# A change to a kernel

A Trainium2 kernel in raw Bass. Each change is traced through the code before it is run; then its result is given, and at the end why.

## The inputs

From the reference program:

~~~python
kernel_name = 'mk_adaln_ffn_d1_seqx_r8_30df48'
_drawn_inputs = setup_inputs
def setup_inputs(seed: int=0):
    np.random.seed(seed)
    _w = jnp.asarray
    def _rec_inputs():
        import jax
        import jax.numpy as jnp
        _rk = jax.random.key(seed)
        x = -7.109e-05 + 0.9999 * jax.random.normal(jax.random.fold_in(_rk, 1), (8, 128, 512), jnp.float32)
        _lenS = 128 - jax.random.randint(jax.random.fold_in(_rk, 7), (8,), 0, max(1, 128 // 4) + 1, jnp.int32)
        _lenS2 = 128 - jax.random.randint(jax.random.fold_in(_rk, 8), (8,), 0, max(1, 128 // 4) + 1, jnp.int32)
        itok_B_0_15 = jax.random.randint(jax.random.fold_in(_rk, 11), (8,), 0, 16, jnp.int32)
        return (x, itok_B_0_15)
    x, itok_B_0_15 = _rec_inputs()
    def _L0_cond_setup():
        import jax, jax.numpy as jnp
        import numpy as np
        SCALING = 16.0 / 16
        key = jax.random.key(seed)
        k1, k2, k3, k4, k5 = jax.random.split(key, 5)
        B, S, D_IN, D_OUT, R, N_ADPT = (8, 256, 512, 512, 16, 16)
        x = jax.random.normal(k1, (B, S, D_IN), dtype=jnp.float32)
        adapter_indices = jax.random.randint(k2, (B,), 0, N_ADPT, dtype=jnp.int32)
        W = jax.random.normal(k3, (D_IN, D_OUT), dtype=jnp.float32) * 0.02
        lora_A = jax.random.normal(k4, (N_ADPT, D_IN, R), dtype=jnp.float32) * 0.02
        lora_B = jax.random.normal(k5, (N_ADPT, R, D_OUT), dtype=jnp.float32) * 0.02
        return {'x': x, 'adapter_indices': adapter_indices, 'W': W, 'lora_A': lora_A, 'lora_B': lora_B}
    _L0_cond_all = _L0_cond_setup()
    _L0_cond_in = {k: v for k, v in _L0_cond_all.items() if k in ('W', 'lora_A', 'lora_B')}
    del _L0_cond_all
    def _L0_ffn_setup():
        import jax, jax.numpy as jnp
        import numpy as np
        BATCH, TOK, DIM, OUT = (4, 256, 512, 512)
        E, R, TOP_K = (8, 16, 2)
        SCALING = 16.0 / R
        key = jax.random.key(seed)
        ks = jax.random.split(key, 6)
        return {'x': jax.random.normal(ks[0], (BATCH, TOK, DIM), dtype=jnp.float32), 'W_base': jax.random.normal(ks[1], (OUT, DIM), dtype=jnp.float32) / np.sqrt(DIM), 'b_base': jax.random.normal(ks[2], (OUT,), dtype=jnp.float32) * 0.01, 'W_gate': jax.random.normal(ks[3], (E, DIM), dtype=jnp.float32) * 0.01, 'A': jax.random.normal(ks[4], (E, R, DIM), dtype=jnp.float32) / np.sqrt(DIM), 'B': jax.random.normal(ks[5], (OUT, OUT // OUT * R * 0 + R), dtype=jnp.float32)[None].repeat(E, 0) * 0.0 + jax.random.normal(ks[5], (E, OUT, R), dtype=jnp.float32) * 0.02}
    _L0_ffn_all = _L0_ffn_setup()
    _L0_ffn_in = {k: v for k, v in _L0_ffn_all.items() if k in ('W_base', 'b_base', 'W_gate', 'A', 'B')}
    del _L0_ffn_all
    return {'x': x, 'itok_B_0_15': itok_B_0_15, 'L0_cond_W': _L0_cond_in['W'], 'L0_cond_lora_A': _L0_cond_in['lora_A'], 'L0_cond_lora_B': _L0_cond_in['lora_B'], 'L0_ffn_W_base': _L0_ffn_in['W_base'], 'L0_ffn_b_base': _L0_ffn_in['b_base'], 'L0_ffn_W_gate': _L0_ffn_in['W_gate'], 'L0_ffn_A': _L0_ffn_in['A'], 'L0_ffn_B': _L0_ffn_in['B']}
def setup_inputs(seed=0):
    import zlib
    import numpy as np
    out = dict(_drawn_inputs(seed))
    spreads = {}
    factors = {'L0_ffn_b_base': 6.242, 'L0_ffn_W_gate': 7.537}
    for name, (base, spread) in spreads.items():
        noise = np.random.default_rng([zlib.crc32(name.encode()), seed]).standard_normal(out[name].shape)
        drawn = base * np.exp(spread * noise) if base else spread * noise
        out[name] = jnp.asarray(drawn.astype(out[name].dtype))
    for name, factor in factors.items():
        out[name] = (out[name] * factor).astype(out[name].dtype)
    return out
~~~

## The kernel

This version passes the check below.

~~~python
from contextlib import ExitStack
import concourse.bass as bass
from concourse import mybir
F32 = mybir.dt.float32
F32R = mybir.dt.float32r
U32 = mybir.dt.uint32
ALU = mybir.AluOpType
ACT = mybir.ActivationFunctionType
P = 128
NT = 8
D = 512
KC = D // P
R = 16
NA = 16
E = 8
ER = E * R
GH = E + ER
WIDE = GH + D
HALF = D // 2
LEFT = GH + HALF
OWN = R + LEFT
TOP = 2
PAIRS = NT // 2
Q = 64
ONES = 3 * R
ROWS = ONES + 2
COLS = Q + ROWS
FIRST = D - P
WARM_UPS = 24
X_EARLY = 4
DMA = 16
def adaln_ffn_kernel(nc, x_t, itok, fold_in, lora, ffn_b, bias, out):
    ctx = ExitStack()
    with ctx:
        def sb(name, shape, dt=F32):
            return ctx.enter_context(nc.sbuf_tensor(name, shape, dt))
        def sem(name):
            return ctx.enter_context(nc.semaphore(name))
        w_raw = sb("w_raw", [P, KC, D + WIDE])
        lora_raw = sb("lora_raw", [P, NT, 2 * KC * R])
        x_raw = sb("x_raw", [P, NT, KC, P])
        ffn_b_raw = sb("ffn_b_raw", [P, D])
        bias_raw = sb("bias_raw", [1, D])
        wt_hi = sb("wt_hi", [P, KC, D], F32R)
        wt_lo = sb("wt_lo", [P, KC, D], F32R)
        wg_hi = sb("wg_hi", [P, KC, WIDE], F32R)
        wg_lo = sb("wg_lo", [P, KC, WIDE], F32R)
        lb_hi = sb("lb_hi", [P, KC, 2, PAIRS, R], F32R)
        lb_lo = sb("lb_lo", [P, KC, 2, PAIRS, R], F32R)
        x_hi = sb("x_hi", [P, NT, KC, P], F32R)
        x_lo = sb("x_lo", [P, NT, KC, P], F32R)
        ffn_b_hi = sb("ffn_b_hi", [P, D], F32R)
        ffn_b_lo = sb("ffn_b_lo", [P, D], F32R)
        bias_hi = sb("bias_hi", [1, D], F32R)
        bias_lo = sb("bias_lo", [1, D], F32R)
        cl_hi = sb("cl_hi", [P, KC, OWN + R], F32R)
        cl_lo = sb("cl_lo", [P, KC, OWN + R], F32R)
        cr_hi = sb("cr_hi", [P, KC, HALF], F32R)
        cr_lo = sb("cr_lo", [P, KC, HALF], F32R)
        bw_hi = sb("bw_hi", [P, WIDE], F32R)
        bw_lo = sb("bw_lo", [P, WIDE], F32R)
        bw_rows = sb("bw_rows", [P, 2, PAIRS, WIDE], F32R)
        xa_rows = sb("xa_rows", [P, 2, P])
        xa_t = sb("xa_t", [P, 2, P], F32R)
        top_val = sb("top_val", [P, 2, 8])
        top_idx = sb("top_idx", [P, 2, 8], U32)
        top_diff = sb("top_diff", [P, 2, TOP])
        top_exp = sb("top_exp", [P, 2, TOP])
        top_sum = sb("top_sum", [P, 2, 1])
        top_rcp = sb("top_rcp", [P, 2, 1])
        onehot = sb("onehot", [P, 2, TOP, E])
        weighted = sb("weighted", [P, 2, TOP, E])
        route = sb("route", [P, 2, E])
        hw = sb("hw", [P, 2, ER])
        hw_hi = sb("hw_hi", [P, 2, P], F32R)
        hw_lo = sb("hw_lo", [P, 2, P], F32R)
        y_out = sb("y_out", [P, NT, D])
        table_warm = sb("table_warm", [P, 1])
        ident = sb("ident", [P, P])
        expert_id = sb("expert_id", [P, E])
        bank = [ctx.enter_context(nc.psum_tensor(f"bank{i}", [P, 512], F32)) for i in range(8)]
        left_bank = bank[0:3] + bank[7:8]
        right_bank = bank[4:6]
        t1_bank, t2_bank = bank[3], bank[6]
        bwl_bank, bwr_bank = bank[6], bank[7]
        w_first_loaded = sem("w_first_loaded")
        wa_loaded = [sem(f"wa_loaded{m}") for m in range(KC)]
        wb_loaded = [sem(f"wb_loaded{m}") for m in range(KC)]
        x_loaded = [sem(f"x_loaded{t}") for t in range(NT)]
        lora_loaded, ffn_b_loaded, bias_loaded = sem("lora_loaded"), sem("ffn_b_loaded"), sem("bias_loaded")
        ident_zero, ident_ready, const_ready = (
            sem("ident_zero"), sem("ident_ready"), sem("const_ready"))
        w_hi_done, w_lo_done = sem("w_hi_done"), sem("w_lo_done")
        gh0_hi_done, gh0_lo_done = sem("gh0_hi_done"), sem("gh0_lo_done")
        lb_hi_done, lb_lo_done = sem("lb_hi_done"), sem("lb_lo_done")
        x_hi_done, x_lo_done = sem("x_hi_done"), sem("x_lo_done")
        ffn_b_hi_done, ffn_b_lo_done = sem("ffn_b_hi_done"), sem("ffn_b_lo_done")
        bias_hi_done, bias_lo_done = sem("bias_hi_done"), sem("bias_lo_done")
        cl_summed, cl_plus_i, cl_hi_done, cl_lo_done = sem("cl_summed"), sem("cl_plus_i"), sem("cl_hi_done"), sem("cl_lo_done")
        cr_summed, cr_plus_i, cr_hi_done, cr_lo_done = sem("cr_summed"), sem("cr_plus_i"), sem("cr_hi_done"), sem("cr_lo_done")
        bw_summed, bw_hi_done, bw_lo_done = sem("bw_summed"), sem("bw_hi_done"), sem("bw_lo_done")
        last_right_copied = sem("last_right_copied")
        even_zeros, odd_zeros = sem("even_zeros"), sem("odd_zeros")
        bw_loaded = [sem(f"bw_loaded{q}") for q in range(PAIRS)]
        bias_rows_loaded = sem("bias_rows_loaded")
        la_hi_done, la_lo_done = sem("la_hi_done"), sem("la_lo_done")
        left_done, xa_hi_done, xa_done, t1_done, xa_t_done = (
            sem("left_done"), sem("xa_hi_done"), sem("xa_done"), sem("t1_done"), sem("xa_t_done"))
        lg_done, lz_done, gate_step, diff_done, exp_done, hw_done = (
            sem("lg_done"), sem("lz_done"), sem("gate_step"), sem("diff_done"), sem("exp_done"), sem("hw_done"))
        t2_done, hw_hi_done, hw_lo_done = sem("t2_done"), sem("hw_hi_done"), sem("hw_lo_done")
        zl_done, zr_done, yl_done, yr_done, out_stored = (
            sem("zl_done"), sem("zr_done"), sem("yl_done"), sem("yr_done"), sem("out_stored"))
        def raw_wt(m):
            return w_raw[:, m, 0:D]
        def raw_gh(m):
            return w_raw[:, m, D:D + GH]
        def wg_cols(m):
            return slice(GH, WIDE) if m == 0 else slice(0, WIDE)
        def raw_wg(m):
            return w_raw[:, m, D:][:, wg_cols(m)]
        def lb(t, h):
            return t[:, :, h]
        def raw_lb(h):
            return lora_raw[:, :, KC * R:].rearrange("p (q h) (c r) -> p h c q r", h=2, c=KC)[:, h]
        def raw_la(t):
            return lora_raw[:, t, 0:KC * R].rearrange("p (c r) -> p c r", c=KC)
        def own_cols(t):
            return slice(0, OWN) if t % 2 == 0 else slice(R, R + OWN)
        def a_cols(t):
            return slice(0, R) if t % 2 == 0 else slice(OWN, OWN + R)
        def left(t):
            return left_bank[t % 4]
        def right(t):
            return right_bank[t % 2][:, 0:HALF]
        def fold_right(i):
            return bank[4 + i // 2][:, i % 2 * HALF:(i % 2 + 1) * HALF]
        GATE = slice(R, R + E)
        H = slice(R + E, R + GH)
        OUT_LEFT = slice(R + GH, OWN)
        LORA_LEFT = slice(R, OWN)
        block = ctx.enter_context(nc.Block())
        @block.sync
        def _(sp):
            sp.dma_start(w_raw[:, 0, FIRST:D + GH], fold_in[0, :, FIRST:D + GH]).then_inc(w_first_loaded, DMA)
            sp.dma_start(w_raw[:, 0, 0:FIRST], fold_in[0, :, 0:FIRST]).then_inc(wa_loaded[0], DMA)
            sp.dma_start(w_raw[:, 0, D + GH:], fold_in[0, :, D + GH:]).then_inc(wb_loaded[0], DMA)
            for m in range(1, KC):
                sp.dma_start(w_raw[:, m, 0:D + GH], fold_in[m, :, 0:D + GH]).then_inc(wa_loaded[m], DMA)
                sp.dma_start(w_raw[:, m, D + GH:], fold_in[m, :, D + GH:]).then_inc(wb_loaded[m], DMA)
            def load_x(t):
                sp.dma_start(x_raw[:, t], x_t[t]).then_inc(x_loaded[t], DMA)
            load_x(0)
            load_x(1)
            sp.dma_start(ffn_b_raw[:], ffn_b).then_inc(ffn_b_loaded, DMA)
            sp.dma_start(bias_raw[:], bias).then_inc(bias_loaded, DMA)
            sp.wait_ge(lora_loaded, NT * DMA)
            for t in range(2, NT):
                load_x(t)
            def spread(part, n, q, loaded):
                for h in range(2):
                    sp.dma_start(bw_rows[h * Q + n * R:h * Q + (n + 1) * R, h, q, :].bitcast(F32),
                                 part[h * Q + q * R:h * Q + (q + 1) * R, :].bitcast(F32)).then_inc(loaded, DMA)
            sp.wait_ge(even_zeros, 1)
            sp.wait_ge(odd_zeros, 1)
            sp.wait_ge(bw_hi_done, 2)
            spread(bw_hi, 0, 0, bw_loaded[0])
            spread(bw_hi, 2, 0, bw_loaded[0])
            sp.wait_ge(bw_lo_done, 2)
            spread(bw_lo, 1, 0, bw_loaded[0])
            for q in range(1, PAIRS):
                spread(bw_hi, 0, q, bw_loaded[q])
                spread(bw_hi, 2, q, bw_loaded[q])
                spread(bw_lo, 1, q, bw_loaded[q])
            for t in range(NT - 1):
                sp.wait_ge(yl_done, t + 1)
                sp.wait_ge(yr_done, t + 1)
                sp.dma_start(out[t], y_out[:, t]).then_inc(out_stored, DMA)
            sp.wait_ge(last_right_copied, 1)
            sp.dma_start(out[NT - 1, :, HALF:], y_out[:, NT - 1, HALF:]).then_inc(out_stored, DMA)
            sp.wait_ge(out_stored, (NT + 1) * DMA)
        @block.gpsimd
        def _(pool):
            _, adapters = nc.values_load_multi_w_load_instructions(
                itok[0:1, :], engines=[mybir.EngineType.Pool], min_val=0, max_val=NA - 1)
            for b in range(NT):
                pool.dma_start(lora_raw[:, b, :], lora[bass.ds(adapters[b], 1), :, :].rearrange("a p c -> (a p) c")).then_inc(lora_loaded, DMA)
            nc.gpsimd.memset(ident[:], 0.0).then_inc(ident_zero, 1)
            pool.wait_ge(ident_zero, 1)
            nc.gpsimd.affine_select(out=ident[:], in_=ident[:], compare_op=ALU.not_equal, fill=1.0, base=0,
                                    pattern=[[-1, P]], channel_multiplier=1).then_inc(ident_ready, 1)
            nc.gpsimd.iota(expert_id[:], pattern=[[1, E]], base=0, channel_multiplier=0,
                           allow_small_or_imprecise_dtypes=True).then_inc(const_ready, 1)
            nc.gpsimd.memset(xa_rows[:], 0.0).then_inc(const_ready, 1)
            pool.wait_ge(const_ready, 2)
            for h in range(2):
                nc.gpsimd.memset(xa_rows[:, :, h * Q + ONES:h * Q + ROWS], 1.0).then_inc(const_ready, 1)
            pool.wait_ge(const_ready, 4)
            nc.gpsimd.memset(bw_rows[:, 1].bitcast(F32), 0.0).then_inc(odd_zeros, 1)
            pool.wait_ge(odd_zeros, 1)
            pool.wait_ge(even_zeros, 1)
            pool.wait_ge(bias_loaded, DMA)
            nc.gpsimd.tensor_copy(bias_hi[:], bias_raw[:]).then_inc(bias_hi_done, 1)
            pool.wait_ge(bias_hi_done, 1)
            nc.gpsimd.tensor_tensor(bias_lo[:], bias_raw[:], bias_hi[:].bitcast(F32), ALU.subtract).then_inc(bias_lo_done, 1)
            pool.wait_ge(bias_lo_done, 1)
            for h in range(2):
                for n, part in enumerate((bias_hi, bias_lo)):
                    row = h * Q + ONES + n
                    pool.dma_start(bw_rows[row:row + 1, h, :, GH:].bitcast(F32),
                                   part[:].bitcast(F32).unsqueeze(1).broadcast_to([1, PAIRS, D])).then_inc(bias_rows_loaded, DMA)
            pool.wait_ge(lora_loaded, NT * DMA)
            for t in range(NT):
                if t >= 2:
                    pool.wait_ge(left_done, t - 1)
                nc.gpsimd.tensor_copy(cl_hi[:, :, a_cols(t)], raw_la(t)).then_inc(la_hi_done, 1)
                pool.wait_ge(la_hi_done, t + 1)
                nc.gpsimd.tensor_tensor(cl_lo[:, :, a_cols(t)], raw_la(t), cl_hi[:, :, a_cols(t)].bitcast(F32),
                                        ALU.subtract).then_inc(la_lo_done, 1)
                pool.wait_ge(la_lo_done, t + 1)
        @block.scalar
        def _(act):
            nc.scalar.activation(table_warm[:], nc.const_aps.tensor(0.0, [P, 1], F32), ACT.Exp)
            act.wait_ge(w_first_loaded, DMA)
            for m in range(KC):
                act.wait_ge(wa_loaded[m], DMA)
                nc.scalar.copy(wt_hi[:, m, :], raw_wt(m)).then_inc(w_hi_done, 1)
                act.wait_ge(wb_loaded[m], DMA)
                nc.scalar.copy(wg_hi[:, m, wg_cols(m)], raw_wg(m)).then_inc(w_hi_done, 1)
            nc.scalar.copy(wg_hi[:, 0, 0:GH], raw_gh(0)).then_inc(gh0_hi_done, 1)
            def split_x(t):
                act.wait_ge(x_loaded[t], DMA)
                nc.scalar.copy(x_hi[:, t], x_raw[:, t]).then_inc(x_hi_done, 1)
            split_x(0)
            split_x(1)
            act.wait_ge(lora_loaded, NT * DMA)
            for h in range(2):
                nc.scalar.copy(lb(lb_hi, h), raw_lb(h)).then_inc(lb_hi_done, 1)
            act.wait_ge(ffn_b_loaded, DMA)
            nc.scalar.copy(ffn_b_hi[:], ffn_b_raw[:]).then_inc(ffn_b_hi_done, 1)
            for i in range(KC):
                act.wait_ge(cl_summed, i + 1)
                if i < 2:
                    act.wait_ge(cl_plus_i, i + 1)
                nc.scalar.copy(cl_hi[:, i, LORA_LEFT], bank[i][:, 0:LEFT]).then_inc(cl_hi_done, 1)
            for n in range(2):
                act.wait_ge(cr_summed, n + 1)
                if n == 1:
                    act.wait_ge(cr_plus_i, 1)
                nc.scalar.copy(cr_hi[:, 2 * n:2 * n + 2, :].rearrange("p c n -> p (c n)"), bank[4 + n][:]).then_inc(cr_hi_done, 1)
            split_x(2)
            act.wait_ge(bw_summed, 1)
            nc.scalar.copy(bw_hi[:, 0:LEFT], bwl_bank[:, 0:LEFT]).then_inc(bw_hi_done, 1)
            nc.scalar.copy(bw_hi[:, LEFT:], bwr_bank[:, 0:HALF]).then_inc(bw_hi_done, 1)
            split_x(3)
            def copy_xa_t(q):
                act.wait_ge(t1_done, q + 1)
                if q >= 2:
                    act.wait_ge(lz_done, q - 1)
                nc.scalar.copy(xa_t[0:COLS, q % 2, :], t1_bank[0:COLS, 0:P]).then_inc(xa_t_done, 1)
            def exp_top(t):
                act.wait_ge(diff_done, t + 1)
                nc.scalar.activation(top_exp[:, t % 2], top_diff[:, t % 2], ACT.Exp,
                                     accum_out=top_sum[:, t % 2]).then_inc(exp_done, 1)
            def split_hw(t):
                act.wait_ge(t2_done, t + 1)
                if t >= 2:
                    act.wait_ge(zr_done, t - 1)
                nc.scalar.copy(hw_hi[:, t % 2, :], t2_bank[:, 0:P]).then_inc(hw_hi_done, 1)
            def copy_left(t):
                act.wait_ge(zl_done, t + 1)
                nc.scalar.copy(y_out[:, t, 0:HALF], left(t)[:, OUT_LEFT]).then_inc(yl_done, 1)
            def copy_right(t):
                act.wait_ge(zr_done, t + 1)
                nc.scalar.copy(y_out[:, t, HALF:], right(t)).then_inc(yr_done, 1)
            for q in range(PAIRS):
                t = 2 * q
                copy_xa_t(q)
                if q >= 1:
                    copy_left(t - 2)
                exp_top(t)
                if q >= 1:
                    copy_right(t - 2)
                    copy_left(t - 1)
                    copy_right(t - 1)
                exp_top(t + 1)
                if t + X_EARLY < NT:
                    split_x(t + X_EARLY)
                split_hw(t)
                if t + X_EARLY < NT:
                    split_x(t + X_EARLY + 1)
                split_hw(t + 1)
            copy_left(NT - 2)
            copy_right(NT - 2)
            copy_left(NT - 1)
            act.wait_ge(yl_done, NT)
            act.dma_start(out[NT - 1, :, 0:HALF], y_out[:, NT - 1, 0:HALF]).then_inc(out_stored, DMA)
        @block.vector
        def _(dve):
            nc.vector.memset(bw_rows[:, 0].bitcast(F32), 0.0).then_inc(even_zeros, 1)
            def lo(out, raw, hi, done):
                nc.vector.tensor_tensor(out, raw, hi.bitcast(F32), ALU.subtract).then_inc(done, 1)
            for m in range(KC):
                dve.wait_ge(w_hi_done, 2 * m + 1)
                lo(wt_lo[:, m, :], raw_wt(m), wt_hi[:, m, :], w_lo_done)
                dve.wait_ge(w_hi_done, 2 * m + 2)
                lo(wg_lo[:, m, wg_cols(m)], raw_wg(m), wg_hi[:, m, wg_cols(m)], w_lo_done)
            dve.wait_ge(gh0_hi_done, 1)
            lo(wg_lo[:, 0, 0:GH], raw_gh(0), wg_hi[:, 0, 0:GH], gh0_lo_done)
            def split_x(t):
                dve.wait_ge(x_hi_done, t + 1)
                lo(x_lo[:, t], x_raw[:, t], x_hi[:, t], x_lo_done)
            split_x(0)
            split_x(1)
            for h in range(2):
                dve.wait_ge(lb_hi_done, h + 1)
                lo(lb(lb_lo, h), raw_lb(h), lb(lb_hi, h), lb_lo_done)
            dve.wait_ge(ffn_b_hi_done, 1)
            lo(ffn_b_lo[:], ffn_b_raw[:], ffn_b_hi[:], ffn_b_lo_done)
            def split_left(i):
                dve.wait_ge(cl_hi_done, i + 1)
                lo(cl_lo[:, i, LORA_LEFT], bank[i][:, 0:LEFT], cl_hi[:, i, LORA_LEFT], cl_lo_done)
            def split_right(n):
                dve.wait_ge(cr_hi_done, n + 1)
                lo(cr_lo[:, 2 * n:2 * n + 2, :].rearrange("p c n -> p (c n)"), bank[4 + n][:],
                   cr_hi[:, 2 * n:2 * n + 2, :].rearrange("p c n -> p (c n)"), cr_lo_done)
            dve.wait_ge(ident_ready, 1)
            for i in range(2):
                dve.wait_ge(cl_summed, i + 1)
                diag = bank[i][:, GH + i * P:GH + (i + 1) * P]
                nc.vector.tensor_tensor(diag, diag, ident[:], ALU.add).then_inc(cl_plus_i, 1)
            for i in range(KC):
                split_left(i)
            dve.wait_ge(cr_summed, 2)
            for n in range(2):
                diag = bank[5][:, n * (HALF + P):n * (HALF + P) + P]
                add = nc.vector.tensor_tensor(diag, diag, ident[:], ALU.add)
            add.then_inc(cr_plus_i, 1)
            for n in range(2):
                split_right(n)
            split_x(2)
            dve.wait_ge(bw_hi_done, 1)
            lo(bw_lo[:, 0:LEFT], bwl_bank[:, 0:LEFT], bw_hi[:, 0:LEFT], bw_lo_done)
            dve.wait_ge(bw_hi_done, 2)
            lo(bw_lo[:, LEFT:], bwr_bank[:, 0:HALF], bw_hi[:, LEFT:], bw_lo_done)
            split_x(3)
            steps = [0]
            def step(instruction):
                instruction.then_inc(gate_step, 1)
                steps[0] += 1
                dve.wait_ge(gate_step, steps[0])
            def split_xa(t):
                q = t // 2
                dve.wait_ge(left_done, t + 1)
                if q >= 2:
                    dve.wait_ge(t1_done, q - 1)
                xa = left(t)[:, a_cols(t)].unsqueeze(1).broadcast_to([P, 2, R])
                at = t % 2 * Q
                rows = xa_rows[:, q % 2, at:at + ONES].rearrange("p (n r) -> p n r", n=3)
                nc.vector.tensor_copy(rows[:, 0:2, :].bitcast(F32R), xa).then_inc(xa_hi_done, 1)
                dve.wait_ge(xa_hi_done, t + 1)
                nc.vector.tensor_tensor(rows[:, 2, :].bitcast(F32R), xa[:, 0, :], rows[:, 0, :], ALU.subtract).then_inc(xa_done, 1)
            def split_hw(t):
                dve.wait_ge(hw_hi_done, t + 1)
                if t >= 2:
                    dve.wait_ge(zr_done, t - 1)
                lo(hw_lo[:, t % 2, :], t2_bank[:, 0:P], hw_hi[:, t % 2, :], hw_lo_done)
            def gate(t):
                n = t % 2
                logits = left(t)[:, GATE]
                h = left(t)[:, H].rearrange("p (e r) -> p e r", e=E)
                dve.wait_ge(lg_done, t // 2 + 1)
                step(nc.vector.max(top_val[:, n], logits))
                nc.vector.tensor_scalar(top_diff[:, n], top_val[:, n, 0:TOP], top_val[:, n, 0:1], None,
                                        ALU.subtract).then_inc(diff_done, 1)
                step(nc.vector.max_index(top_idx[:, n], top_val[:, n], logits))
                step(nc.vector.tensor_tensor(onehot[:, n], expert_id[:].unsqueeze(1).broadcast_to([P, TOP, E]),
                                             top_idx[:, n, 0:TOP].unsqueeze(2).broadcast_to([P, TOP, E]), ALU.is_equal))
                dve.wait_ge(exp_done, t + 1)
                nc.vector.reciprocal(top_rcp[:, n], top_sum[:, n])
                step(nc.vector.tensor_tensor(weighted[:, n], onehot[:, n],
                                             top_exp[:, n].unsqueeze(2).broadcast_to([P, TOP, E]), ALU.mult))
                step(nc.vector.tensor_tensor(route[:, n], weighted[:, n, 0, :], weighted[:, n, 1, :], ALU.add))
                if t >= 2:
                    dve.wait_ge(t2_done, t - 1)
                nc.vector.scalar_tensor_tensor(out=hw[:, n].rearrange("p (e r) -> p e r", e=E), in0=h,
                                               scalar=top_rcp[:, n], in1=route[:, n].unsqueeze(2).broadcast_to([P, E, R]),
                                               op0=ALU.mult, op1=ALU.mult).then_inc(hw_done, 1)
            dve.wait_ge(const_ready, 4)
            split_xa(0)
            split_xa(1)
            for t in range(0, NT, 2):
                gate(t)
                gate(t + 1)
                if t + 2 < NT:
                    split_xa(t + 2)
                split_hw(t)
                if t + X_EARLY < NT:
                    split_x(t + X_EARLY)
                if t + 2 < NT:
                    split_xa(t + 3)
                split_hw(t + 1)
                if t + X_EARLY < NT:
                    split_x(t + X_EARLY + 1)
            dve.wait_ge(zr_done, NT)
            nc.vector.tensor_copy(y_out[:, NT - 1, HALF:], right(NT - 1)).then_inc(last_right_copied, 1)
        @block.tensor
        def _(pe):
            def product(out, a_hi, a_lo, b_hi, b_lo, first, last):
                nc.tensor.matmul(out, a_hi, b_hi, start=first, stop=False, skip_group_check=True)
                nc.tensor.matmul(out, a_hi, b_lo, start=False, stop=False, skip_group_check=True)
                return nc.tensor.matmul(out, a_lo, b_hi, start=False, stop=last, skip_group_check=True)
            def fold_pass(m, w, wg):
                cols = slice(GH, LEFT) if m == 0 else slice(0, LEFT)
                for i in range(KC):
                    rows = slice(i * P, (i + 1) * P)
                    nc.tensor.matmul(bank[i][:, cols], w[:, m, rows], wg[:, m, cols],
                                     start=False, stop=False, skip_group_check=True)
                    nc.tensor.matmul(fold_right(i), w[:, m, rows], wg[:, m, LEFT:],
                                     start=(m == 0 and w is wt_hi and wg is wg_hi and i % 2 == 0), stop=False, skip_group_check=True)
            def Left(t, chunks):
                pe.wait_ge(x_lo_done, t + 1)
                pe.wait_ge(la_lo_done, t + 1)
                if t >= 4:
                    pe.wait_ge(yl_done, t - 3)
                for c in chunks:
                    if t == 0:
                        pe.wait_ge(cl_lo_done, c + 1)
                    mm = product(left(t)[:, own_cols(t)], x_hi[:, t, c, :], x_lo[:, t, c, :],
                                 cl_hi[:, c, own_cols(t)], cl_lo[:, c, own_cols(t)], c == 0, False)
                if chunks[-1] == KC - 1:
                    mm.then_inc(left_done, 1)
            def Right(t, chunks):
                if t >= 2 and chunks[0] == 0:
                    pe.wait_ge(yr_done, t - 1)
                for c in chunks:
                    if t == 0:
                        pe.wait_ge(cr_lo_done, c // 2 + 1)
                    product(right(t), x_hi[:, t, c, :], x_lo[:, t, c, :], cr_hi[:, c, :], cr_lo[:, c, :], c == 0, False)
            def T1(q):
                pe.wait_ge(xa_done, 2 * q + 2)
                if q == 0:
                    pe.wait_ge(ident_ready, 1)
                    pe.wait_ge(const_ready, 4)
                if q >= 1:
                    pe.wait_ge(xa_t_done, q)
                nc.tensor.transpose(t1_bank[0:COLS, 0:P], xa_rows[:, q % 2, 0:COLS], ident[:]).then_inc(t1_done, 1)
            def Lora_left(q):
                pe.wait_ge(xa_t_done, q + 1)
                if q == 0:
                    pe.wait_ge(even_zeros, 1)
                    pe.wait_ge(odd_zeros, 1)
                    pe.wait_ge(bias_rows_loaded, 4 * DMA)
                pe.wait_ge(bw_loaded[q], 6 * DMA)
                for t in (2 * q, 2 * q + 1):
                    mm = nc.tensor.matmul(left(t)[:, LORA_LEFT], xa_t[0:COLS, q % 2, :], bw_rows[0:COLS, t % 2, q, 0:LEFT],
                                          start=False, stop=False, skip_group_check=True)
                mm.then_inc(lg_done, 1)
            def Lora_right(q):
                for t in (2 * q, 2 * q + 1):
                    mm = nc.tensor.matmul(right(t), xa_t[0:COLS, q % 2, :], bw_rows[0:COLS, t % 2, q, LEFT:],
                                          start=False, stop=False, skip_group_check=True)
                mm.then_inc(lz_done, 1)
            def T2(t):
                pe.wait_ge(hw_done, t + 1)
                if t == 0:
                    pe.wait_ge(bw_lo_done, 2)
                if t >= 1:
                    pe.wait_ge(hw_lo_done, t)
                nc.tensor.transpose(t2_bank[:, 0:P], hw[:, t % 2, :], ident[:]).then_inc(t2_done, 1)
            def Delta(t):
                if t == 0:
                    pe.wait_ge(ffn_b_lo_done, 1)
                pe.wait_ge(hw_lo_done, t + 1)
                product(left(t)[:, OUT_LEFT], hw_hi[:, t % 2, :], hw_lo[:, t % 2, :], ffn_b_hi[:, 0:HALF], ffn_b_lo[:, 0:HALF],
                        False, True).then_inc(zl_done, 1)
                product(right(t), hw_hi[:, t % 2, :], hw_lo[:, t % 2, :], ffn_b_hi[:, HALF:], ffn_b_lo[:, HALF:],
                        False, True).then_inc(zr_done, 1)
            def Last_delta():
                t = NT - 1
                halves = ((left(t)[:, OUT_LEFT], slice(0, HALF), zl_done), (right(t), slice(HALF, D), zr_done))
                pe.wait_ge(hw_hi_done, t + 1)
                for z, cols, _ in halves:
                    nc.tensor.matmul(z, hw_hi[:, t % 2, :], ffn_b_hi[:, cols], start=False, stop=False, skip_group_check=True)
                    nc.tensor.matmul(z, hw_hi[:, t % 2, :], ffn_b_lo[:, cols], start=False, stop=False, skip_group_check=True)
                pe.wait_ge(hw_lo_done, t + 1)
                for z, cols, done in halves:
                    nc.tensor.matmul(z, hw_lo[:, t % 2, :], ffn_b_hi[:, cols], start=False, stop=True, skip_group_check=True).then_inc(done, 1)
            ones = nc.const_aps.tensor(1.0, [P, P], mybir.dt.bfloat16)
            for _ in range(WARM_UPS):
                nc.tensor.matmul(bwr_bank[:, 0:P], ones, ones, start=True, stop=True)
            pe.wait_ge(w_first_loaded, DMA)
            for i in (3, 0, 1, 2):
                if i == 0:
                    pe.wait_ge(wa_loaded[0], DMA)
                nc.tensor.matmul(bank[i][:, 0:GH], w_raw[:, 0, i * P:(i + 1) * P], raw_gh(0),
                                 start=True, stop=False, skip_group_check=True)
            for m in range(KC - 1):
                pe.wait_ge(w_hi_done, 2 * m + 2)
                fold_pass(m, wt_hi, wg_hi)
                pe.wait_ge(w_lo_done, 2 * m + 1)
                fold_pass(m, wt_lo, wg_hi)
                pe.wait_ge(w_lo_done, 2 * m + 2)
                fold_pass(m, wt_hi, wg_lo)
            m = KC - 1
            pe.wait_ge(w_lo_done, 2 * KC)
            for i in range(KC):
                rows = slice(i * P, (i + 1) * P)
                product(bank[i][:, 0:LEFT], wt_hi[:, m, rows], wt_lo[:, m, rows], wg_hi[:, m, 0:LEFT], wg_lo[:, m, 0:LEFT],
                        False, True).then_inc(cl_summed, 1)
            for i in range(KC):
                rows = slice(i * P, (i + 1) * P)
                mm = product(fold_right(i), wt_hi[:, m, rows], wt_lo[:, m, rows], wg_hi[:, m, LEFT:], wg_lo[:, m, LEFT:],
                             False, True)
                if i % 2 == 1:
                    mm.then_inc(cr_summed, 1)
            pe.wait_ge(lb_lo_done, 2)
            pe.wait_ge(gh0_lo_done, 1)
            for m in range(KC):
                b_hi, b_lo = lb_hi[:, m].rearrange("p h q r -> p (h q r)"), lb_lo[:, m].rearrange("p h q r -> p (h q r)")
                product(bwl_bank[:, 0:LEFT], b_hi, b_lo, wg_hi[:, m, 0:LEFT], wg_lo[:, m, 0:LEFT], m == 0, m == KC - 1)
                mm = product(bwr_bank[:, 0:HALF], b_hi, b_lo, wg_hi[:, m, LEFT:], wg_lo[:, m, LEFT:], m == 0, m == KC - 1)
            mm.then_inc(bw_summed, 1)
            ALL = (0, 1, 2, 3)
            Left(0, ALL)
            Left(1, ALL)
            Right(0, ALL)
            T1(0)
            Right(1, ALL)
            Lora_left(0)
            Lora_right(0)
            Left(2, ALL)
            T2(0)
            Left(3, ALL)
            T2(1)
            Delta(0)
            T1(1)
            Delta(1)
            Lora_left(1)
            Left(4, ALL)
            T2(2)
            Left(5, ALL)
            T2(3)
            for q in range(2, PAIRS):
                t = 2 * q
                Right(t - 2, ALL)
                T1(q)
                Right(t - 1, ALL)
                Lora_left(q)
                Lora_right(q - 1)
                Delta(t - 2)
                Delta(t - 1)
                if t + 2 < NT:
                    Left(t + 2, ALL)
                    T2(t)
                    Left(t + 3, ALL)
                    T2(t + 1)
            t = NT - 2
            Right(t, ALL)
            T2(t)
            Right(t + 1, (0, 1))
            T2(t + 1)
            Right(t + 1, (2, 3))
            Lora_right(PAIRS - 1)
            Delta(t)
            Last_delta()
def kernel(x, itok_B_0_15, L0_cond_W, L0_cond_lora_A, L0_cond_lora_B, L0_ffn_W_base, L0_ffn_b_base,
           L0_ffn_W_gate, L0_ffn_A, L0_ffn_B):
    import numpy as np
    import concourse.bacc as bacc
    from concourse.bass_utils import run_bass_kernel_spmd
    a = np.asarray
    def chunked(w):
        return a(w).reshape(KC, P, -1)
    fold_in = np.concatenate([chunked(a(L0_cond_W).T), chunked(a(L0_ffn_W_gate).T),
                              chunked(a(L0_ffn_A).reshape(ER, D).T), chunked(a(L0_ffn_W_base).T)], axis=2)
    lora_a = a(L0_cond_lora_A).reshape(NA, KC, P, R).transpose(0, 2, 1, 3).reshape(NA, P, KC * R)
    lora_b = a(L0_cond_lora_B).transpose(0, 2, 1).reshape(NA, KC, P, R).transpose(0, 2, 1, 3).reshape(NA, P, KC * R)
    arrays = {
        "x_t": a(x).reshape(NT, P, KC, P).transpose(0, 3, 2, 1),
        "itok": a(itok_B_0_15).reshape(1, NT),
        "fold_in": fold_in,
        "lora": np.concatenate([lora_a, lora_b], axis=2),
        "ffn_b": a(L0_ffn_B).transpose(0, 2, 1).reshape(ER, D),
        "bias": a(L0_ffn_b_base).reshape(1, D),
    }
    arrays = {name: np.ascontiguousarray(v) for name, v in arrays.items()}
    nc = bacc.Bacc("TRN2", target_bir_lowering=False, num_devices=1)
    args = [nc.dram_tensor(name, v.shape, mybir.dt.from_np(v.dtype), kind="ExternalInput").ap()
            for name, v in arrays.items()]
    out = nc.dram_tensor("out", (NT, P, D), F32, kind="ExternalOutput").ap()
    adaln_ffn_kernel(nc, *args, out)
    result = run_bass_kernel_spmd(nc, [arrays], core_ids=[0])
    return result.results[0]["out"]
~~~

## The check

Each version is built for the chip and then run in the instruction-level simulator with its race detector on. The run must end, and the outputs must be finite and agree with the reference within bounds. A version can fail by a data race, a semaphore race, a deadlock, NaN or inf, wrong values, a read of memory that it has not written, or a refusal by the build. The simulator fills memory that was never written with NaN and refuses most reads of bytes that still belong to an earlier tile. The race detector takes semaphore waits and drains, with what follows from them, as order. Queue order serves between TensorE's matmuls and transposes, except in the row-tile case below; on another engine it does not order a compute instruction's write after an earlier compute instruction's read, whatever the distance. It also counts as data races, when nothing orders them, two engines on one PSUM bank and 32-partition quadrant, reads included; two matmuls from different row tiles of one tiling mode into one bank and quadrant; and two Pool instructions in which different Q7 cores both read or both write the same 16 partitions, the cores being counted from each operand's start partition. A wait on an engine's compute instruction covers its earlier compute instructions. Most reads of SBUF or PSUM bytes last written under another tensor's name are refused, padding included.

## Change 1, to the kernel above

~~~diff
--- before.py
+++ after.py
@@ -177,6 +177,7 @@
                 sp.wait_ge(yr_done, t + 1)
                 sp.dma_start(out[t], y_out[:, t]).then_inc(out_stored, DMA)
             sp.wait_ge(last_right_copied, 1)
+            sp.wait_ge(yr_done, NT)
             sp.dma_start(out[NT - 1, :, HALF:], y_out[:, NT - 1, HALF:]).then_inc(out_stored, DMA)
             sp.wait_ge(out_stored, (NT + 1) * DMA)
         @block.gpsimd
@@ -293,6 +294,8 @@
             copy_left(NT - 2)
             copy_right(NT - 2)
             copy_left(NT - 1)
+            act.wait_ge(zr_done, NT)
+            nc.scalar.copy(y_out[:, NT - 1, HALF + P:], right(NT - 1)[:, P:]).then_inc(yr_done, 1)
             act.wait_ge(yl_done, NT)
             act.dma_start(out[NT - 1, :, 0:HALF], y_out[:, NT - 1, 0:HALF]).then_inc(out_stored, DMA)
         @block.vector
@@ -403,7 +406,7 @@
                 if t + X_EARLY < NT:
                     split_x(t + X_EARLY + 1)
             dve.wait_ge(zr_done, NT)
-            nc.vector.tensor_copy(y_out[:, NT - 1, HALF:], right(NT - 1)).then_inc(last_right_copied, 1)
+            nc.vector.tensor_copy(y_out[:, NT - 1, HALF:HALF + P], right(NT - 1)[:, 0:P]).then_inc(last_right_copied, 1)
         @block.tensor
         def _(pe):
             def product(out, a_hi, a_lo, b_hi, b_lo, first, last):
@@ -456,8 +459,8 @@
                     mm = nc.tensor.matmul(left(t)[:, LORA_LEFT], xa_t[0:COLS, q % 2, :], bw_rows[0:COLS, t % 2, q, 0:LEFT],
                                           start=False, stop=False, skip_group_check=True)
                 mm.then_inc(lg_done, 1)
-            def Lora_right(q):
-                for t in (2 * q, 2 * q + 1):
+            def Lora_right(q, tiles):
+                for t in tiles:
                     mm = nc.tensor.matmul(right(t), xa_t[0:COLS, q % 2, :], bw_rows[0:COLS, t % 2, q, LEFT:],
                                           start=False, stop=False, skip_group_check=True)
                 mm.then_inc(lz_done, 1)
@@ -476,16 +479,6 @@
                         False, True).then_inc(zl_done, 1)
                 product(right(t), hw_hi[:, t % 2, :], hw_lo[:, t % 2, :], ffn_b_hi[:, HALF:], ffn_b_lo[:, HALF:],
                         False, True).then_inc(zr_done, 1)
-            def Last_delta():
-                t = NT - 1
-                halves = ((left(t)[:, OUT_LEFT], slice(0, HALF), zl_done), (right(t), slice(HALF, D), zr_done))
-                pe.wait_ge(hw_hi_done, t + 1)
-                for z, cols, _ in halves:
-                    nc.tensor.matmul(z, hw_hi[:, t % 2, :], ffn_b_hi[:, cols], start=False, stop=False, skip_group_check=True)
-                    nc.tensor.matmul(z, hw_hi[:, t % 2, :], ffn_b_lo[:, cols], start=False, stop=False, skip_group_check=True)
-                pe.wait_ge(hw_lo_done, t + 1)
-                for z, cols, done in halves:
-                    nc.tensor.matmul(z, hw_lo[:, t % 2, :], ffn_b_hi[:, cols], start=False, stop=True, skip_group_check=True).then_inc(done, 1)
             ones = nc.const_aps.tensor(1.0, [P, P], mybir.dt.bfloat16)
             for _ in range(WARM_UPS):
                 nc.tensor.matmul(bwr_bank[:, 0:P], ones, ones, start=True, stop=True)
@@ -528,7 +521,7 @@
             T1(0)
             Right(1, ALL)
             Lora_left(0)
-            Lora_right(0)
+            Lora_right(0, (0, 1))
             Left(2, ALL)
             T2(0)
             Left(3, ALL)
@@ -547,7 +540,7 @@
                 T1(q)
                 Right(t - 1, ALL)
                 Lora_left(q)
-                Lora_right(q - 1)
+                Lora_right(q - 1, (t - 2, t - 1))
                 Delta(t - 2)
                 Delta(t - 1)
                 if t + 2 < NT:
@@ -559,11 +552,12 @@
             Right(t, ALL)
             T2(t)
             Right(t + 1, (0, 1))
+            Lora_right(PAIRS - 1, (t,))
             T2(t + 1)
+            Delta(t)
             Right(t + 1, (2, 3))
-            Lora_right(PAIRS - 1)
-            Delta(t)
-            Last_delta()
+            Lora_right(PAIRS - 1, (t + 1,))
+            Delta(t + 1)
 def kernel(x, itok_B_0_15, L0_cond_W, L0_cond_lora_A, L0_cond_lora_B, L0_ffn_W_base, L0_ffn_b_base,
            L0_ffn_W_gate, L0_ffn_A, L0_ffn_B):
     import numpy as np
~~~

### Trace

1. The hunks, in order.
- SP: adds `sp.wait_ge(yr_done, NT)` before the store of `out[7, :, HALF:]`.
- ScalarE: adds a wait `zr_done >= 8` and a copy of `right(7)[:, P:]` into `y_out[:, 7, 384:512]`, incrementing `yr_done`.
- VectorE: the last copy shrinks to `right(7)[:, 0:P]` into `y_out[:, 7, 256:384]`, still incrementing `last_right_copied`.
- TensorE: `Lora_right` takes a list of tiles; one `lz_done` increment per call.
- TensorE: `Last_delta` is removed, with its waits on `hw_hi_done` and `hw_lo_done` and its increments of `zl_done`, `zr_done`.
- TensorE: two call sites of `Lora_right` pass explicit tiles.
- TensorE tail: new order, `Lora_right(3, ...)` split in two, `Delta(6)` moved up, `Delta(7)` added. Banks 4, 5, 2, 7 and 6.

2. Call sites of `Lora_right`. The first passes `(0, 1)` for q = 0, as `(2q, 2q+1)` gave. In the loop, q = 2 has t = 4 and calls `Lora_right(1, (2, 3))`; q = 3 has t = 6 and calls `Lora_right(2, (4, 5))`. Both equal the old tile pairs. The instruction streams are identical up to the tail.

3. `lz_done`. Old count: 4 increments. New count: 5, since q = 3 is called twice. Can the extra increment meet a wait? The only wait is `act.wait_ge(lz_done, q - 1)` for q >= 2, values 1 and 2. These come from `Lora_right(0)` and `Lora_right(1)`. The fourth and fifth increments come after `Lora_left(3)`, which waits `xa_t_done >= 4`, itself behind the wait for value 2. The extra increment changes no wait.

4. The new tail on TensorE, t = 6: `Right(6, ALL)`, `T2(6)`, `Right(7, (0,1))`, `Lora_right(3, (6,))`, `T2(7)`, `Delta(6)`, `Right(7, (2,3))`, `Lora_right(3, (7,))`, `Delta(7)`. Banks: `right(6)` is `bank[4]`, `right(7)` is `bank[5]`, `left(6)` is `left_bank[2]` = `bank[2]`, `left(7)` is `left_bank[3]` = `bank[7]`, `t2_bank` is `bank[6]`.
Accumulation: bank 4 gets `start=True` at chunk 0 of `Right(6)`, then the LoRA matmul, then `Delta(6)`. Bank 5 gets `start=True` at chunk 0 of `Right(7)`, then chunks 1, 2, 3, the LoRA matmul, `Delta(7)`. No `start=True` lands in either bank in mid-group, so every term adds. The Trainium skill, page "TensorE: Matmul & The Clock Gate", states that matmuls start and end in program order, so the `zr_done` increment on the last matmul covers the earlier ones. All these matmuls take operands from partition 0, so no second row tile is involved.

5. Operands of the moved `Lora_right(3, (6,))`. It reads `xa_t[0:COLS, 1, :]` and `bw_rows[0:COLS, 0, 3, LEFT:]`. `Lora_left(3)` earlier in the stream waited `xa_t_done >= 4` and `bw_loaded[3] >= 96`. No later `copy_xa_t` exists to overwrite slot 1. Closed by those two waits, and for the bias rows by `bias_rows_loaded >= 64` in `Lora_left(0)`.

6. Deadlock in the tail? `T2(7)` waits `hw_done >= 8` and `hw_lo_done >= 7`. VectorE at t = 6 runs `gate(6)`, `gate(7)`, `split_hw(6)`, `split_hw(7)`. `gate(7)` needs `exp_done >= 8` and `t2_done >= 6`; `split_hw(6)` needs `hw_hi_done >= 7` and `zr_done >= 5`. ScalarE at q = 3 needs `zr_done >= 6` before `exp_top(7)`, given by `Delta(5)` in the loop, and `t2_done >= 7` from `T2(6)`. All lie before `T2(7)`. `Delta(6)` waits `hw_lo_done >= 7`, already met. `Delta(7)` waits `hw_lo_done >= 8`: ScalarE `split_hw(7)` needs `t2_done >= 8` and `zr_done >= 6`, VectorE needs `hw_hi_done >= 8`. All are available after `T2(7)`. No cycle forms.

7. Removal of `Last_delta`. Its wait `hw_hi_done >= 8` goes, but `hw_lo_done >= 8` in `Delta(7)` follows from VectorE's `dve.wait_ge(hw_hi_done, t + 1)`. `zl_done` and `zr_done` each still reach 8, one increment per `Delta`. Does `Delta(6)` or `Delta(7)` write a left bank that `gate` still reads? `T2(7)` waited `hw_done >= 8`, the last VectorE read of banks 2 and 7. Does ScalarE `copy_left(7)` read bank 7 while TensorE writes it? It waits `zl_done >= 8`, and the remaining product of `Delta(7)` writes bank 5. `copy_right(6)` reads bank 4 after `zr_done >= 7`; TensorE by then writes only banks 5 and 7. Both are clear.

8. `yr_done`. `copy_right` runs for t = 0, 1 (q = 1), 2, 3 (q = 2), 4, 5 (q = 3), then 6: seven increments. The new copy makes eight, all from ScalarE. The SP wait for 8 is met only by it. The SP loop waits for 1 to 7 and `Right(t)` waits for at most 6; the eighth increment follows the seventh on the same engine. The store of `y_out[:, 7, HALF:]` now waits for both writers: `last_right_copied >= 1` and `yr_done >= 8`. The SBUF columns are 256:384 and 384:512, disjoint and together complete; each copy has shape [128, 128] fp32, and PSUM is a legal source for both engines. ScalarE's own DMA reads `y_out[:, 7, 0:HALF]` behind `yl_done >= 8`, apart from both.

9. The two readers of `right(7)`. `right(t)` is `right_bank[t % 2][:, 0:HALF]`, so both copies read `bank[5]`, partitions 0 to 127, all four quadrants. VectorE reads columns 0:128, ScalarE columns 128:256.
VectorE: `dve.wait_ge(zr_done, NT)`, then its copy. ScalarE: `act.wait_ge(zr_done, NT)`, then its copy. Both are released by the same increment, on the last matmul of `Delta(7)`.
Is there an order between them? ScalarE never waits on `last_right_copied`; only SP does. VectorE never waits on `yr_done`. ScalarE's latest wait on VectorE is `diff_done >= 8`, long before; through TensorE it knows `hw_lo_done >= 8`, which is the VectorE instruction before the copy, not the copy. VectorE knows ScalarE up to `hw_hi_done >= 8`, which precedes `copy_left(6)`. So neither copy is ordered after the other.
Do disjoint columns save it? The Trainium skill, page "PSUM — Partial Sum Buffer", states that two engines on one bank and quadrant collide, a ScalarE read against a VectorE read included, and disjoint columns of the bank too. The check counts the same pair as a data race, reads included. In the version before, only VectorE read bank 5 after `zr_done >= 8`; ScalarE's previous read, `copy_right(5)`, was ordered by `yr_done >= 6` in `Right(7, (0, 1))`.

10. Weighing. Counts, accumulation flags, liveness, operands and the final stores all close on printed lines. One fault stands: the unordered ScalarE and VectorE reads of `bank[5]` in step 9. The missing order holds on every schedule, since no semaphore path joins the two copies, and nothing earlier in the run fails. The build has no new space or illegal operand to refuse. The forecast is a data race, reported as a PSUM bank conflict on bank 5 at the end of the kernel.

Verdict before the run: it fails with a data race (chance of passing: 3 in 100).

### Result

The version failed with a data race.

~~~text
PsumBankConflict: PSUM bank conflict (core 0): Activation READ(bank5) and the earlier DVE READ(bank5) both use PSUM bank 5, partitions 0-31, and nothing orders them: the earlier instruction is DVE instruction #122 and engine Activation is only synchronized with DVE instructions through #121.
Prior Instruction I-699 : DVE TensorCopy wait:S[zr_done]>=8 out=[dt.float32@y_out_set+3840:[[4096, 128], [1, 128]]] in=[dt.float32@bank5_set:[[512, 128], [1, 128]]]  update:S[last_right_copied]++1
Current Instruction I-443 : ACT TensorCopy wait:S[zr_done]>=8 out=[dt.float32@y_out_set+3968:[[4096, 128], [1, 128]]] in=[dt.float32@bank5_set+128:[[512, 128], [1, 128]]]  update:S[yr_done]++1
~~~

## Trying a fix

Step 9 found this fault: DVE instruction #122 (I-699, columns 0:128) and Activation's I-443 (columns 128:256) read bank 5 unordered. Splitting by partitions at `Q` instead of columns at `P` leaves them no common quadrant and keeps both engines copying; a wait would put them in sequence.

~~~diff
--- before.py
+++ after.py
@@ -296,5 +296,5 @@
             copy_left(NT - 1)
             act.wait_ge(zr_done, NT)
-            nc.scalar.copy(y_out[:, NT - 1, HALF + P:], right(NT - 1)[:, P:]).then_inc(yr_done, 1)
+            nc.scalar.copy(y_out[Q:, NT - 1, HALF:], right(NT - 1)[Q:, :]).then_inc(yr_done, 1)
             act.wait_ge(yl_done, NT)
             act.dma_start(out[NT - 1, :, 0:HALF], y_out[:, NT - 1, 0:HALF]).then_inc(out_stored, DMA)
@@ -407,5 +407,5 @@
                     split_x(t + X_EARLY + 1)
             dve.wait_ge(zr_done, NT)
-            nc.vector.tensor_copy(y_out[:, NT - 1, HALF:HALF + P], right(NT - 1)[:, 0:P]).then_inc(last_right_copied, 1)
+            nc.vector.tensor_copy(y_out[0:Q, NT - 1, HALF:], right(NT - 1)[0:Q, :]).then_inc(last_right_copied, 1)
         @block.tensor
         def _(pe):
~~~

`Q` is 64, so VectorE reads quadrants 0 and 1 of bank 5 and ScalarE quadrants 2 and 3, both behind `zr_done >= 8`. Together they write all of `y_out[:, 7, 256:512]`, and SP's store waits for both. Semaphore counts stay as they were. The risk is a conflict elsewhere in the reordered tail that this message hid; the hand-offs of banks 2, 4, 6 and 7 there are ordered by their waits, so a pass is likely. Chance of passing: 93 in 100.

The patched version passed the check.

The run confirms that the race detector takes the two last copies as free of conflict and that the reordered tail passes with them; the patched version was not run on a chip. The patch cures the fault: ScalarE and VectorE still copy `right(7)` without an order between them, now from separate quadrants of bank 5. It gives up only the split by columns.

## Why change 1 failed

The rule comes from the Trainium skill, page "PSUM — Partial Sum Buffer": two engines may not use one bank and 32-partition quadrant at once, reads and disjoint columns included, while different quadrants of one bank are free. Before the change, VectorE alone read bank 5 after `zr_done >= 8`.

A run on a chip would be harmed if the two copies overlap, which nothing prevents: the page reports a `PSUM_COLLISION` error and states that colliding readers mostly get wrong data. This kernel on a chip: not run.

The trace in hindsight. Step 9 decided it, and its path through `hw_lo_done >= 8` fits the message's "synchronized with DVE instructions through #121". The counts hold on a recount: 5 increments of `lz_done`, 8 of `yr_done`, columns 256:384 and 384:512 (3840 − 3584 = 256, 3968 − 3584 = 384). The patched version keeps the new TensorE tail, every `yr_done` wait and `copy_left(7)`, and its pass in the simulator agrees with steps 3 to 8, except that the two copies of step 8 now divide `y_out[:, 7, HALF:]` by partitions.

To carry over. When a PSUM evacuation is split between ScalarE and VectorE, resolve each source to its bank and quadrants: a split by columns of one bank can collide unless something orders the two copies, and a shared wait on the producer does not order one copy after the other. A split by whole quadrants needs no such order.
